# A change to a kernel

A Trainium2 kernel in raw Bass. Each change is traced through the code before it is run; then its result is given, and at the end why.

## The inputs

From the reference program:

~~~python
kernel_name = 'mk_seq_preln_d2_jaxref_r4_fa5cc8'
~~~

The reference program's inputs, by name, type and shape:

~~~text
L0_attn_hidden_states: float32 [16, 512, 256]
L0_attn_w_q: float32 [256, 256]
L0_attn_w_k: float32 [256, 256]
L0_attn_w_v: float32 [256, 256]
L0_attn_w_o: float32 [256, 256]
L0_ffn_fast_b: float32 [16, 16]
L0_ffn_w_fc: float32 [1024, 256]
L0_ffn_w_proj: float32 [256, 1024]
L0_ffn_u: float32 [1024, 16]
L0_ffn_v: float32 [16, 256]
L0_ffn_gate: float32 []
L1_attn_qkv_w: float32 [768, 256]
L1_attn_qkv_b: float32 [768]
L1_attn_out_w: float32 [256, 256]
L1_attn_out_b: float32 [256]
L1_ffn_W_in: float32 [2040, 256]
L1_ffn_b_in: float32 [2040]
L1_ffn_W_out: float32 [256, 2040]
~~~

## The kernel

This version passes the check below. Parts that the changes do not touch are left out, as marked.

~~~python
import concourse.bass as bass
from concourse import mybir
from contextlib import ExitStack
import numpy as np
F32 = mybir.dt.float32
F16 = mybir.dt.float16
ACT = mybir.ActivationFunctionType
ALU = mybir.AluOpType
AX = mybir.AxisListType
P = 128
B, S, D = 16, 512, 256
T = S // P
KD = D // P
H = 16
HD = D // H
HH = P // HD
G = 4
NG = H // G
QSCALE = HD ** -0.5
BLK = 256
F0 = 1024
M0 = F0 // P
PAR, DEPTH = 8, 7
NODES = 2 ** (DEPTH + 1) - 1
INNER = 2 ** DEPTH - 1
LEAVES = NODES - INNER
EPS = 1e-5
RANK = 16
HI, LO = 0, 1
QPART = [HI, HI, LO]
KPART = [HI, LO, HI]
SLOTS = len(QPART)
WS = 64.0
HALF = 64
MROW = SLOTS * HD
NMR = 3 * (S // BLK)
KROWS = MROW + NMR
PAIR = 2
PAIRS = B // PAIR
PHASES = 8
ATT = {0: 0, 1: 1, 4: 2, 5: 3}
NATT = len(ATT)
UNITS = PAIR * M0
TREES = PAIR * PAR
LEAD = 7
ROWS = G * NMR
def build(nc, t, out):
    ctx = ExitStack()
    with ctx:
        def sb(name, shape, dt=F32):
            return ctx.enter_context(nc.sbuf_tensor(name, shape, dt))
        def sem(name):
            return ctx.enter_context(nc.semaphore(name))
# ... lines 54 to 108 left out
        def halves(q):
            return x[q][:].rearrange("p (a b) d -> p a (b d)", a=2)
# ... lines 111 to 120 left out
        ps = ctx.enter_context(nc.psum_tensor("ps", [P, 8, S], F32))
# ... lines 122 to 135 left out
        x_in = [sem(f"x_in{q}") for q in range(PAIR)]
# ... lines 137 to 151 left out
        stack = [sem("stack0"), sem("stack1")]
# ... lines 153 to 157 left out
        mstack = [sem("mstack0"), sem("mstack1")]
# ... lines 159 to 200 left out
        ALL_IN = 16 * (len(loads) - PAIR)
# ... lines 202 to 208 left out
        TERN = 18
        NORM = {0: 0, 1: 1, 2: 2, 4: 3, 3: 4, 5: 5, 6: 6, 7: 7}
        DONE = {0: 0, 2: 1, 1: 2, 3: 3, 4: 4, 5: 5, 6: 6, 7: 7}
        T_BANK = {0: (7, 6), 1: (6, 7), 2: (1, 7), 3: (6, 7), 4: (0, 1), 5: (6, 7), 6: (1, 7), 7: (7, 6)}
        Q_BANK = {0: (6, 7, 6, 7), 1: (7, 7, 7, 7), 4: (0, 1, 6, 7), 5: (7, 7, 7, 7)}
        V_BANK = {0: (6, 7), 1: (7, 7), 4: (0, 1), 5: (7, 7)}
        N_BANK = {0: (7, 7, 7, 7), 1: (7, 0, 1, 7), 4: (7, 7, 7, 7), 5: (7, 6, 7, 6)}
        A_BANK = {0: (7, 0), 1: (0, 1), 4: (7, 0), 5: (7, 6)}
        P_BANK = {0: (1, 0), 1: (7, 6), 4: (1, 0), 5: (7, 6)}
        FFN = {2: 0, 3: 1, 6: 2, 7: 3}
        NFFN = len(FFN)
# ... lines 220 to 224 left out
        def sel_at(a, leaf):
            return bank[leaf if a < TREES - 4 else 6 + leaf]
        @block.sync
        def _(sp):
            for dst, src in loads[:-PAIR]:
                sp.dma_start(dst, src).then_inc(w_in, 16)
            for q in range(PAIR):
                sp.dma_start(*loads[len(loads) - PAIR + q]).then_inc(y_out[q], 16)
            def load(q, wrap):
                sp.dma_start(x[q][:], t["x"][bass.ds(wrap * PAIR + q, 1)].rearrange("o (t p) d -> p (o t) d", p=P)).then_inc(x_in[q], 16)
            load(0, 0)
            load(1, 0)
            sp.wait_ge(w_lo, len(w_parts))
            for half in range(2):
                sp.dma_start(kst[half * HALF + MROW:half * HALF + KROWS].rearrange("p q a s -> p (q a) s"),
                             t["krows"].bitcast(F16).rearrange("r (a s) -> r a s", a=H)).then_inc(krows_in, 16)
            def stack_up(n, ai, c):
                hf, (dst, slots) = c // 2, ((qst, QPART), (kst, KPART))[c % 2]
                for part in (HI, LO):
                    sp.wait_ge((qk_hi, qk_lo)[part], n * 4 + (c + 1))
                    for s in range(SLOTS):
                        if slots[s] == part:
                            for half in range(2):
                                sp.dma_start(dst[half * HALF + s * HD:half * HALF + (s + 1) * HD, ai % 2, hf * G:(hf + 1) * G, :],
                                             parts[half * HALF:(half + 1) * HALF, part, c, :]).then_inc(stack[hf], 16)
            def rows_up(n, ai, g):
                sp.wait_ge(mrow_sb, n * NG + (g + 1))
                for half in range(2):
                    sp.dma_start(qst[half * HALF + MROW:half * HALF + KROWS, ai % 2, 2 * g:2 * g + 2, :],
                                 nrow[half * (ROWS // 2):(half + 1) * (ROWS // 2), g % 2, :]).then_inc(mstack[g % 2], 16)
            def send(b, q):
                sp.wait_ge(x_upd, (b * PHASES + 6 + q) * 2 + 2)
                sp.dma_start(out[bass.ds(b * PAIR + q, 1)].rearrange("o (t p) d -> p (o t) d", p=P),
                             xs[q].rearrange("p a (b d) -> p (a b) d", b=2)).then_inc(y_out[q], 16)
            def replace(b, q):
                sp.wait_ge(ln_h, b * (PHASES * T) + (7 + q) * T)
                sp.dma_start(xs[q], halves(q)).then_inc(x_kept[q], 16)
                sp.wait_ge(x_kept[q], b * 16 + 16)
                load(q, (b + 1) % PAIRS)
            for c in range(4):
                stack_up(0, 0, c)
            rows_up(0, 0, 0)
            with sp.Fori(0, PAIRS) as b:
                for ai in range(NATT):
                    n = b * NATT + ai
                    if ai % 2 == 0:
                        rows_up(n, ai, 1)
                        stack_up(n + 1, ai + 1, 0)
                        stack_up(n + 1, ai + 1, 1)
                        rows_up(n, ai, 2)
                        rows_up(n, ai, 3)
                        stack_up(n + 1, ai + 1, 2)
                        stack_up(n + 1, ai + 1, 3)
                        rows_up(n + 1, ai + 1, 0)
                    else:
                        for g in range(1, NG):
                            rows_up(n, ai, g)
                    if ai == 1:
                        for c in range(4):
                            stack_up(n + 1, ai + 1, c)
                        rows_up(n + 1, ai + 1, 0)
                sp.wait_ge(pv_step, b * (NATT * H) + NATT * H)
                replace(b, 0)
                replace(b, 1)
                n4 = (b + 1) * NATT
                stack_up(n4, 0, 0)
                stack_up(n4, 0, 1)
                send(b, 0)
                stack_up(n4, 0, 2)
                stack_up(n4, 0, 3)
                rows_up(n4, 0, 0)
                send(b, 1)
            for q in range(PAIR):
                sp.wait_ge(y_out[q], 16 * PAIRS + 16)
            for q in range(PAIR):
                sp.wait_ge(x_in[q], 16 * (PAIRS + 1))
                sp.wait_ge(stack[q], (16 * 4 * SLOTS) * (PAIRS * NATT + 1))
            sp.wait_ge(mstack[0], 64 * PAIRS * NATT + 32)
        @block.gpsimd
        def _(pool):
            nc.gpsimd.memset(mhalf[:], -0.5).then_inc(pool_set, 1)
            nc.gpsimd.memset(zero[:], 0.0).then_inc(pool_set, 1)
            pool.wait_ge(pool_set, 2)
            pool.wait_ge(w_in, ALL_IN)
            def rstd_of(b, ph):
                pool.wait_ge(ln_mv, (b * PHASES + NORM[ph]) * 7 + 7)
                nc.gpsimd.tensor_tensor(rstd[:], vpe[:], mhalf[:], ALU.pow).then_inc(ln_rstd, 1)
            def qk_low(n, c):
                pool.wait_ge(qk_sb, n * 4 + (c + 1))
                nc.gpsimd.tensor_tensor(parts[:, LO, c, :], qk[:, c % 2, :], parts[:, HI, c, :], ALU.subtract).then_inc(qk_lo, 1)
            def split_maxima(n, l, g):
                u, k = g % 2, n * (4 * NG) + 4 * g
                pool.wait_ge(max_rd, n * (H * T) + (g + 1) * (G * T))
                a = nmax[:, u] if l == 0 else nmax[:, u, :, 0:1, :].to_broadcast([P, T * 2, 2, 2])
                nc.gpsimd.tensor_tensor(np_[:, u, :, 0], a, zero[:].to_broadcast([P, T * 2, 2, 2]), ALU.add).then_inc(msplit, 1)
                pool.wait_ge(msplit, k + 1)
                nc.gpsimd.tensor_tensor(nres[:, u], a, np_[:, u, :, 0], ALU.subtract).then_inc(msplit, 1)
                pool.wait_ge(msplit, k + 2)
                nc.gpsimd.tensor_tensor(np_[:, u, :, 1], nres[:, u], zero[:].to_broadcast([P, T * 2, 2, 2]), ALU.add).then_inc(msplit, 1)
                pool.wait_ge(msplit, k + 3)
                nc.gpsimd.tensor_tensor(np_[:, u, :, 2], nres[:, u], np_[:, u, :, 1], ALU.subtract).then_inc(msplit, 1)
            def add_bias(b, q):
                pool.wait_ge(ln_h, b * (PHASES * T) + (NORM[4 + q] + 1) * T)
                nc.gpsimd.tensor_tensor(x[q][:], x[q][:], bo[:].rearrange("p (o d) -> p o d", o=1).to_broadcast([P, T, D]),
                                        ALU.add).then_inc(xb_done, 1)
            def square(b, c):
                pool.wait_ge(relu_rd, b * UNITS + (c + 1))
                nc.gpsimd.tensor_tensor(r2[:, c % 4, :], rr[:, c % 4, :], rr[:, c % 4, :], ALU.mult).then_inc(sq, 1)
            def square_low(b, c):
                pool.wait_ge(sq_hi, b * UNITS + (c + 1))
                nc.gpsimd.tensor_tensor(rlo[:, c % M0, :], r2[:, c % 4, :], rhi[:, c % M0, :], ALU.subtract).then_inc(sq_lo, 1)
            def ffn_residual(b, q):
                for half in range(2):
                    pool.wait_ge(scl_mul, (b * PAIR + q) * 2 + (half + 1))
                    nc.gpsimd.tensor_tensor(halves(q)[:, half, :], scaled[:, half, :], halves(q)[:, half, :], ALU.add).then_inc(x_upd, 1)
            def attention_even(b, ph):
                n, l = b * NATT + ATT[ph], ph // 4
                if l:
                    rstd_of(b, 5)
                split_maxima(n, l, 1)
                qk_low(n + 1, 0)
                split_maxima(n, l, 2)
                qk_low(n + 1, 1)
                split_maxima(n, l, 3)
                if l:
                    add_bias(b, 0)
                qk_low(n + 1, 2)
                split_maxima(n + 1, l, 0)
                qk_low(n + 1, 3)
            def attention_odd(b, ph):
                n, l = b * NATT + ATT[ph], ph // 4
                split_maxima(n, l, 1)
                split_maxima(n, l, 2)
                split_maxima(n, l, 3)
                if l:
                    add_bias(b, 1)
                rstd_of(b, ph + 1)
            def leaf_low(b, a):
                for leaf, rows in ((0, INNER), (1, LEAVES)):
                    pool.wait_ge(mhi_sb, b * (2 * TREES) + (2 * a + leaf + 1))
                    nc.gpsimd.tensor_tensor(mlo[0:rows, a % 2, leaf, :], masked[0:rows, a % 2, leaf, :],
                                            mhi[0:rows, a % 2, leaf, :], ALU.subtract).then_inc(mlo_sb, 1)
            rstd_of(0, 0)
            for c in range(4):
                qk_low(0, c)
            split_maxima(0, 0, 0)
            rstd_of(0, 1)
            with pool.Fori(0, PAIRS) as b:
                attention_even(b, 0)
                attention_odd(b, 1)
                for c in range(M0):
                    square(b, c)
                ffn_residual(b, 0)
                rstd_of(b, 4)
                rstd_of(b, 3)
                n2 = b * NATT + 2
                for c in range(4):
                    qk_low(n2, c)
                square(b, 8)
                square(b, 9)
# ... lines 385 to 387 left out
                    square_low(b, c - 1)
                split_maxima(n2, 1, 0)
                square(b, 15)
                square_low(b, 14)
                square_low(b, 15)
                ffn_residual(b, 1)
                attention_even(b, 4)
                attention_odd(b, 5)
                n4 = (b + 1) * NATT
                for a in range(TREES):
                    if a == 5:
                        rstd_of(b, 7)
                    if a == 6:
                        rstd_of(b + 1, 0)
                    if a == 9:
                        qk_low(n4, 0)
                        qk_low(n4, 1)
                    if a == 10:
                        rstd_of(b + 1, 1)
                    if a == 11:
                        qk_low(n4, 2)
                        qk_low(n4, 3)
                    leaf_low(b, a)
                    if a == 14:
                        split_maxima(n4, 0, 0)
        @block.scalar
        def _(act):
            act.wait_ge(w_in, ALL_IN)
            nc.scalar.activation(wabs, raw_fc.rearrange("p k n -> p (k n)"), ACT.Abs).then_inc(abs_done, 1)
            act.wait_ge(mean_ps, 2)
            nc.scalar.activation(wabs, raw_pr.rearrange("p k n -> p (k n)"), ACT.Abs).then_inc(abs_done, 1)
            act.wait_ge(g1_ps, 2)
            nc.scalar.activation(g1, ps[0:RANK, 4:6, :].rearrange("p a s -> p (a s)"), ACT.Copy).then_inc(g1_sb, 1)
            for i, (raw, hi, lo) in enumerate(w_parts):
                if i == len(w_parts) - 1:
                    act.wait_ge(tern, TERN)
                nc.scalar.activation(hi, raw, ACT.Copy, scale=WS).then_inc(w_hi, 1)
            def hT_high(b, ph, k):
                act.wait_ge(hT_ps, (b * PHASES + NORM[ph]) * KD + (k + 1))
                nc.scalar.activation(hT[ph % 2][:, HI, k, :], bank[T_BANK[ph][k]], ACT.Copy).then_inc(hT_hi, 1)
            def qk_read(n, ph, c):
                l = ph // 4
                act.wait_ge(qk_ps, n * 4 + (c + 1))
                scale = (1.0 if c % 2 else QSCALE) / WS
                bias = bqk[:, c:c + 1] if l else 0.0
                src = bank[Q_BANK[ph][c]]
                nc.scalar.activation(parts[:, HI, c, :], src, ACT.Identity, scale=scale, bias=bias).then_inc(qk_hi, 1)
                if c >= 2:
                    act.wait_ge(qk_lo, n * 4 + (c - 1))
                nc.scalar.activation(qk[:, c % 2, :], src, ACT.Identity, scale=scale, bias=bias).then_inc(qk_sb, 1)
            def values(n, ph, j):
                act.wait_ge(v_ps, n * 2 + (j + 1))
                nc.scalar.activation(vn[:, ph % 2, 2 * j:2 * j + 2, :, 0:HD].rearrange("p t a d -> p (t a) d"),
                                     bank[V_BANK[ph][j]].rearrange("p (a d) -> p a d", d=HD), ACT.Copy, scale=1.0 / WS).then_inc(v_sb, 1)
            def row_read(n, g):
                act.wait_ge(mrow_ps, n * NG + (g + 1))
                if g >= 2:
                    act.wait_ge(mstack[g % 2], n * (2 * 32) + 32 * (g // 2))
                nc.scalar.activation(nrow[:, g % 2, :], row_bank[:, 0:S], ACT.Copy).then_inc(mrow_sb, 1)
            def out_read(n, ph, g):
                act.wait_ge(pv_step, n * H + (g + 1) * T)
                nc.scalar.activation(oT[:, group_at(ph, g), :], bank[6], ACT.Copy).then_inc(oT_sb, 1)
            def attn_high(n, ph, k):
                act.wait_ge(aT_ps, n * KD + (k + 1))
                nc.scalar.activation(hT[ph % 2][:, HI, k, :], bank[A_BANK[ph][k]], ACT.Copy).then_inc(aT_hi, 1)
            def exps(b, ph, s, hf):
                n, g = b * NATT + ATT[ph], s // G
                act.wait_ge(exp_ps, n * (2 * H) + (2 * s + hf + 1))
                if ph == 0 and s == 4 and hf == 1:
                    for q in range(PAIR):
                        act.wait_ge(y_out[q], b * 16 + 16)
                nc.scalar.activation(probs[:, g % 2, 2 * hf:2 * hf + 2, s % G, :],
                                     ps[:, 2 + 2 * hf:4 + 2 * hf, :], ACT.Exp).then_inc(exp_rd, 1)
            def attention_even(b, ph):
                n, nxt = b * NATT + ATT[ph], ph + 1
                for s in range(H):
                    exps(b, ph, s, 0)
                    if s % G == 3 and s > 3:
                        out_read(n, ph, s // G - 1)
                    exps(b, ph, s, 1)
                    if s % G == 1:
                        row_read(*((n, (s + 3) // G) if s < 13 else (n + 1, 0)))
                    if s in (1, 2):
                        hT_high(b, nxt, s - 1)
                    if s in (3, 4):
                        qk_read(n + 1, nxt, s - 3)
                    if s in (7, 8) and nxt < 4:
                        values(n + 1, nxt, s - 7)
                    if s in (11, 12):
                        qk_read(n + 1, nxt, s - 9)
            def attention_odd(b, ph):
                n, nxt = b * NATT + ATT[ph], ph + 1
                for s in range(H):
                    exps(b, ph, s, 0)
                    if s == 3:
                        out_read(n - 1, ph - 1, NG - 1)
                    if s % G == 3 and s > 3:
                        out_read(n, ph, s // G - 1)
                    exps(b, ph, s, 1)
                    if s % G == 1 and s < 13:
                        row_read(n, (s + 3) // G)
                    if s in (8, 9):
                        attn_high(n - 1, ph - 1, s - 8)
                    if s == 14:
                        hT_high(b, nxt, 0)
                        hT_high(b, nxt, 1)
            def relu(b, c):
                act.wait_ge(fc_ps, b * UNITS + (c + 1))
                if c >= 4:
                    act.wait_ge(sq, b * UNITS + (c - 3))
                nc.scalar.activation(rr[:, c % 4, :], bank[2 + c % 2], ACT.Relu, scale=1.0 / WS).then_inc(relu_rd, 1)
            def square_high(b, c):
                act.wait_ge(sq, b * UNITS + (c + 1))
                nc.scalar.activation(rhi[:, c % M0, :], r2[:, c % 4, :], ACT.Copy).then_inc(sq_hi, 1)
            hT_high(0, 0, 0)
            hT_high(0, 0, 1)
            qk_read(0, 0, 0)
            qk_read(0, 0, 1)
            values(0, 0, 0)
            values(0, 0, 1)
            qk_read(0, 0, 2)
            qk_read(0, 0, 3)
            row_read(0, 0)
            with act.Fori(0, PAIRS) as b:
                attention_even(b, 0)
                attention_odd(b, 1)
                n1 = b * NATT + 1
                relu(b, 0)
                relu(b, 1)
                square_high(b, 0)
                relu(b, 2)
                square_high(b, 1)
                out_read(n1, 1, NG - 1)
                for c in range(3, M0):
                    relu(b, c)
                    square_high(b, c - 1)
                square_high(b, M0 - 1)
                attn_high(n1, 1, 0)
                attn_high(n1, 1, 1)
                n2 = b * NATT + 2
                hT_high(b, 4, 0)
                hT_high(b, 4, 1)
# ... lines 530 to 541 left out
                square_high(b, 15)
                row_read(n2, 0)
                attention_even(b, 4)
                attention_odd(b, 5)
                n3, n4 = b * NATT + 3, (b + 1) * NATT
                for a in range(TREES):
                    for leaf, rows in ((1, LEAVES), (0, INNER)):
                        if leaf:
                            act.wait_ge(lg_ps, b * (2 * TREES) + (2 * a + 2))
                            if a >= 2:
                                act.wait_ge(masked_sb, b * (2 * TREES) + 2 * (a - 1))
                        else:
                            act.wait_ge(dec_sb, b * TREES + (a + 1))
                        nc.scalar.activation(actv[0:rows, a % 2, leaf, :], bank[2 + leaf][0:rows], ACT.Silu, scale=1.0 / WS,
                                             bias=bin_[0:rows, a % PAR, leaf:leaf + 1]).then_inc(lg_act, 1)
                    if a == 1:
                        out_read(n3, 5, NG - 1)
                    if a == 3:
                        attn_high(n3, 5, 0)
                        attn_high(n3, 5, 1)
                    if a == 6:
                        hT_high(b, 7, 0)
                        hT_high(b, 7, 1)
                    if a == 8:
                        hT_high(b + 1, 0, 0)
                        hT_high(b + 1, 0, 1)
                    if a == 9:
                        qk_read(n4, 0, 0)
                        qk_read(n4, 0, 1)
                    if a == 10:
                        values(n4, 0, 0)
                        values(n4, 0, 1)
                    if a == 11:
                        qk_read(n4, 0, 2)
                        qk_read(n4, 0, 3)
                    for leaf, rows in ((0, INNER), (1, LEAVES)):
                        act.wait_ge(masked_sb, b * (2 * TREES) + (2 * a + leaf + 1))
                        nc.scalar.activation(mhi[0:rows, a % 2, leaf, :], masked[0:rows, a % 2, leaf, :], ACT.Copy).then_inc(mhi_sb, 1)
                row_read(n4, 0)
        @block.vector
        def _(dve):
            dve.wait_ge(w_in, ALL_IN)
            nc.vector.memset(onesf, 1.0 / D).then_inc(ones_set, 1)
            nc.vector.memset(onesp, 1.0 / F0).then_inc(ones_set, 1)
            nc.vector.tensor_scalar_mul(bqk[:, 0:4:2], bqk[:, 0:4:2], QSCALE).then_inc(ones_set, 1)
            nc.vector.tensor_scalar_mul(binw[:], bin_[:], WS).then_inc(ones_set, 1)
            v3 = lambda a, k, w: a[:, 0:k * w].rearrange("p (k n) -> p k n", k=k)
            bc = lambda a, k, w: a[:, 0:w].rearrange("p (o n) -> p o n", o=1).to_broadcast([P, k, w])
            dve.wait_ge(mean_ps, 2)
            nc.vector.tensor_scalar_max(scl, ps[:, 0:2, :].rearrange("p a s -> p (a s)"), 1e-5).then_inc(tern, 1)
            dve.wait_ge(tern, 1)
# ... lines 593 to 629 left out
            def arrived(b, q):
                dve.wait_ge(x_in[q], b * 16 + 16)
                for tt in range(T):
                    stats_of(q, tt)
            def moments(b, ph):
                m = b * PHASES + NORM[ph]
                even, odd = stats[:, :, 0:3], stats[:, :, 3:6]
                dve.wait_ge(ln_stats, m * T + T)
                nc.vector.tensor_tensor(mean[:], even[:, :, 1], odd[:, :, 1], ALU.add).then_inc(ln_mv, 1)
                nc.vector.tensor_tensor(dif[:], even[:, :, 1], odd[:, :, 1], ALU.subtract).then_inc(ln_mv, 1)
                nc.vector.tensor_tensor(vpe[:], even[:, :, 2], odd[:, :, 2], ALU.add).then_inc(ln_mv, 1)
                dve.wait_ge(ln_mv, m * 7 + 3)
                nc.vector.tensor_scalar(mean[:], mean[:], 0.5, None, ALU.mult).then_inc(ln_mv, 1)
                nc.vector.tensor_tensor(dif[:], dif[:], dif[:], ALU.mult).then_inc(ln_mv, 1)
                nc.vector.tensor_scalar(vpe[:], vpe[:], 1.0 / D, EPS, ALU.mult, ALU.add).then_inc(ln_mv, 1)
                dve.wait_ge(ln_mv, m * 7 + 6)
                nc.vector.scalar_tensor_tensor(vpe[:], dif[:], 0.25, vpe[:], ALU.mult, ALU.add).then_inc(ln_mv, 1)
            def normalise(b, ph):
                dve.wait_ge(ln_rstd, b * PHASES + (NORM[ph] + 1))
                for tt in range(T):
                    nc.vector.tensor_scalar(h[:, tt, :], x[ph % 2][:, tt, :], mean[:, tt:tt + 1], rstd[:, tt:tt + 1],
                                            ALU.subtract, ALU.mult).then_inc(ln_h, 1)
            def hT_low(b, ph, k):
                dve.wait_ge(hT_hi, (b * PHASES + NORM[ph]) * KD + (k + 1))
                nc.vector.tensor_tensor(hT[ph % 2][:, LO, k, :], bank[T_BANK[ph][k]], hT[ph % 2][:, HI, k, :], ALU.subtract).then_inc(hT_lo, 1)
            def values(n, ph, j):
                dve.wait_ge(v_ps, n * 2 + (j + 1))
                nc.vector.scalar_tensor_tensor(
                    vn[:, ph % 2, 2 * j:2 * j + 2, :, 0:HD],
                    bank[V_BANK[ph][j]].rearrange("p (t a d) -> p t a d", t=2, d=HD), 1.0 / WS,
                    bv[:].rearrange("p (o a d) -> p o a d", o=1, d=HD).to_broadcast([P, 2, H, HD]), ALU.mult, ALU.add).then_inc(v_sb, 1)
# ... lines 661 to 681 left out
            def attn_residual(b, ph, half):
                q = ph % 2
                dve.wait_ge(proj_ps, (b * NATT + ATT[ph]) * 2 + (half + 1))
                if ph // 4 == 1:
                    dve.wait_ge(xb_done, b * PAIR + (q + 1))
# ... lines 687 to 697 left out
            def tree_residual(b, q):
                dve.wait_ge(x_kept[q], b * 16 + 16)
                for half in range(2):
                    dve.wait_ge(acc_ps, (b * NFFN + 2 + q) * 2 + (half + 1))
                    nc.vector.scalar_tensor_tensor(xs[q][:, half, :], bank[4 + half], 1.0 / WS, xs[q][:, half, :],
                                                   ALU.mult, ALU.add).then_inc(x_upd, 1)
# ... lines 704 to 706 left out
            def attention_even(b, ph):
                n, l, nxt = b * NATT + ATT[ph], ph // 4, ph + 1
                for s in range(H):
                    ahead = (n, l, s + LEAD) if s + LEAD < H else (n + 1, l, s + LEAD - H)
                    maxima(*ahead, (0, 1))
                    if s == 0 and l:
                        stats_after(b, 3, 0)
                        stats_after(b, 3, 1)
                    if s == 1 and l:
                        normalise(b, 5)
                    if s in (2, 3):
                        hT_low(b, nxt, s - 2)
                    if s in (8, 9) and l:
                        values(n + 1, nxt, s - 8)
                    maxima(*ahead, (2, 3))
                    if s == 0 and l:
                        moments(b, 5)
            def attention_odd(b, ph):
                n, l, nxt = b * NATT + ATT[ph], ph // 4, ph + 1
                for s in range(H):
                    if s + LEAD < H:
                        maxima(n, l, s + LEAD, (0, 1))
                    if s in (4, 5):
                        natural(n - 1, ph - 1, s - 4)
                    if s in (7, 8):
                        natural(n - 1, ph - 1, s - 5)
                    if s in (9, 10):
                        attn_low(n - 1, ph - 1, s - 9)
                    if s in (11, 12):
                        attn_residual(b, ph - 1, s - 11)
                        stats_after(b, ph - 1, s - 11)
                    if s == 12:
                        moments(b, nxt)
                        normalise(b, nxt)
                    if s == 15:
                        hT_low(b, nxt, 0)
                        hT_low(b, nxt, 1)
                    if s + LEAD < H:
                        maxima(n, l, s + LEAD, (2, 3))
            arrived(0, 0)
            moments(0, 0)
            normalise(0, 0)
            hT_low(0, 0, 0)
            hT_low(0, 0, 1)
            for e in range(LEAD):
                maxima(0, 0, e, range(T))
            arrived(0, 1)
            moments(0, 1)
            normalise(0, 1)
            with dve.Fori(0, PAIRS) as b:
                attention_even(b, 0)
                attention_odd(b, 1)
                n1 = b * NATT + 1
                square_low(b, 0)
                square_low(b, 1)
                for tt in range(3):
                    natural(n1, 1, tt)
                square_low(b, 2)
                natural(n1, 1, 3)
                for c in range(3, M0):
                    square_low(b, c)
                ffn_scale(b, 0)
# ... lines 769 to 781 left out
                normalise(b, 3)
                n2 = b * NATT + 2
                hT_low(b, 3, 0)
                hT_low(b, 3, 1)
# ... lines 786 to 793 left out
                attention_odd(b, 5)
                n3, n4 = b * NATT + 3, (b + 1) * NATT
                def lead_tiles(i):
                    e, tt = lead[i]
                    maxima(n4, 0, e, (tt, tt + 1))
                for a in range(TREES):
# ... lines 800 to 806 left out
                            natural(n3, 5, tt)
                    if a == 3:
                        attn_low(n3, 5, 0)
                        attn_low(n3, 5, 1)
                    if a == 4:
                        attn_residual(b, 5, 0)
                        stats_after(b, 5, 0)
                        attn_residual(b, 5, 1)
                        stats_after(b, 5, 1)
                    if a == 5:
                        moments(b, 7)
                        normalise(b, 7)
                    if a == 6:
                        hT_low(b, 7, 0)
                        hT_low(b, 7, 1)
                        arrived(b + 1, 0)
                        moments(b + 1, 0)
                    if a == 7:
                        normalise(b + 1, 0)
                    if a == 8:
                        hT_low(b + 1, 0, 0)
                        hT_low(b + 1, 0, 1)
                    if a == 9:
                        tree_residual(b, 0)
                    if a == 10:
                        arrived(b + 1, 1)
                        moments(b + 1, 1)
                    if a == 12:
                        lead_tiles(0)
                    if a > 12:
                        lead_tiles(2 + 3 * (a - 13))
                        lead_tiles(3 + 3 * (a - 13))
                    for leaf, rows in ((0, INNER), (1, LEAVES)):
                        dve.wait_ge(sel_ps, b * (2 * TREES) + (2 * a + leaf + 1))
                        dve.wait_ge(lg_act, b * (2 * TREES) + (2 * a + 2))
                        if a >= 2:
                            dve.wait_ge(mlo_sb, b * (2 * TREES) + (2 * (a - 2) + leaf + 1))
                        nc.vector.scalar_tensor_tensor(
                            masked[0:rows, a % 2, leaf, :], sel_at(a, leaf)[0:rows], thr[0:rows, leaf:leaf + 1],
                            actv[0:rows, a % 2, leaf, :], ALU.is_equal, ALU.mult).then_inc(masked_sb, 1)
                    if a == 10:
                        normalise(b + 1, 1)
                    if a >= 12:
                        lead_tiles(1 + 3 * (a - 12))
                lead_tiles(11)
                tree_residual(b, 1)
                lead_tiles(12)
                lead_tiles(13)
        @block.tensor
        def _(pe):
            mm = nc.tensor.matmul
            pe.wait_ge(w_in, ALL_IN)
            pe.wait_ge(ones_set, 4)
            pe.wait_ge(abs_done, 1)
            for j in range(2):
                for k in range(KD):
                    i = mm(bank[j], onesf, wabs[:, k * F0 + j * S:k * F0 + (j + 1) * S], start=k == 0, stop=k == KD - 1)
                i.then_inc(mean_ps, 1)
            pe.wait_ge(abs_done, 2)
            for k in range(M0):
# ... lines 867 to 878 left out
            PRODUCTS = ((HI, HI), (LO, HI), (HI, LO))
            def by_weight(out_ps, w, col, width, src, arrive=None):
                for k in range(KD):
                    if arrive:
                        arrive(k)
                    for i, (a, c) in enumerate(PRODUCTS):
                        ins = mm(out_ps, w[:, a, k, col:col + width], src[:, c, k, :], start=k + i == 0, stop=k == KD - 1 and i == 2)
                return ins
            def by_token(out_ps, w, tt, src):
# ... lines 888 to 891 left out
            def transposed(b, ph, k):
                m = b * PHASES + NORM[ph]
                pe.wait_ge(ln_h, m * T + T)
                for tt in range(T):
                    i = nc.tensor.transpose(bank[T_BANK[ph][k]][:, tt * P:(tt + 1) * P], h[:, tt, k * P:(k + 1) * P], idf[:])
                i.then_inc(hT_ps, 1)
            def hT_read(b, ph, k):
                pe.wait_ge(hT_hi, (b * PHASES + NORM[ph]) * KD + (k + 1))
                pe.wait_ge(hT_lo, (b * PHASES + NORM[ph]) * KD + (k + 1))
            def qk_unit(n, ph, c, part=None):
                l, out_ps = ph // 4, bank[Q_BANK[ph][c]]
                for k in range(KD):
                    if part in (None, k):
                        for i, (a, d) in enumerate(PRODUCTS):
                            ins = mm(out_ps, (wq, wk)[c % 2][l][:, a, k, c // 2 * P:c // 2 * P + P], hT[ph % 2][:, d, k, :],
                                     start=k + i == 0, stop=k == KD - 1 and i == 2)
                if part in (None, KD - 1):
                    ins.then_inc(qk_ps, 1)
            def v_unit(n, ph, j, part=None):
                l = ph // 4
                for i in range(2):
                    if part in (None, i):
                        ins = by_token(bank[V_BANK[ph][j]][:, i * D:(i + 1) * D], wv[l], 2 * j + i, hT[ph % 2])
                if part in (None, 1):
                    ins.then_inc(v_ps, 1)
            def maxima(n, ai, e, tt, first=True):
                v = T * e + tt
                if first and e % (2 * G) == 0 and tt == 0:
                    pe.wait_ge(stack[e // (2 * G)], n * (16 * 4 * SLOTS) + 16 * 4 * SLOTS)
                if first or v >= 2:
                    pe.wait_ge(max_rd, n * (H * T) + (v - 1))
                lo, hi = e % 2 * HALF, e % 2 * HALF + MROW
                mm(bank[tt % 2], qst[lo:hi, ai % 2, e // 2, tt * P:(tt + 1) * P], kst[lo:hi, ai % 2, e // 2, :],
                   start=True, stop=True).then_inc(max_ps, 1)
            def maxima_rows(n, g):
                pe.wait_ge(msplit, n * (4 * NG) + 4 * (g + 1))
                for tt in range(T):
                    i = nc.tensor.transpose(row_bank[:, tt * P:(tt + 1) * P], npart[:, g % 2, tt, :], idb[:])
                i.then_inc(mrow_ps, 1)
# ... lines 931 to 945 left out
            def natural(n, ph, tt):
                for g in range(NG):
                    i = nc.tensor.transpose(bank[N_BANK[ph][tt]][:, g * P:(g + 1) * P], oT[:, group_at(ph, g), tt * P:(tt + 1) * P], idf[:])
                i.then_inc(nat_ps, 1)
# ... lines 950 to 970 left out
            def attention_even(b, ph):
                ai, nxt = ATT[ph], ph + 1
                n = b * NATT + ai
                for s in range(H):
                    ahead = (n, ai, s + LEAD) if s + LEAD < H else (n + 1, ai + 1, s + LEAD - H)
                    if s % G == 0:
                        g = s // G
                        pe.wait_ge(mstack[g % 2], n * (2 * 32) + 32 * (g // 2 + 1))
                    pair_of_tiles(b, ph, n, ahead, s, 0)
                    if s >= G:
                        weighted(n, ai, s // G - 1, s % G)
                    pair_of_tiles(b, ph, n, ahead, s, 1)
                    if s == 1:
                        maxima_rows(n, 1)
                        transposed(b, nxt, 0)
                    if s == 2:
                        pe.wait_ge(mrow_sb, n * NG + 2)
                        transposed(b, nxt, 1)
                    if s == 3:
                        hT_read(b, nxt, 0)
                        hT_read(b, nxt, 1)
                        qk_unit(n + 1, nxt, 0)
                    if s == 4:
                        pe.wait_ge(qk_sb, (n + 1) * 4 + 1)
                        qk_unit(n + 1, nxt, 1)
                    if s == 5:
                        pe.wait_ge(qk_sb, (n + 1) * 4 + 2)
                        maxima_rows(n, 2)
                    if s == 6:
                        pe.wait_ge(mrow_sb, n * NG + 3)
                        v_unit(n + 1, nxt, 0, 0)
                    if s == 7:
                        v_unit(n + 1, nxt, 0, 1)
                    if s == 8:
                        pe.wait_ge(v_sb, (n + 1) * 2 + 1)
                        v_unit(n + 1, nxt, 1)
                    if s == 9:
                        pe.wait_ge(v_sb, (n + 1) * 2 + 2)
                        maxima_rows(n, 3)
                    if s == 10:
                        pe.wait_ge(mrow_sb, n * NG + 4)
                        qk_unit(n + 1, nxt, 2, 0)
                    if s == 11:
                        qk_unit(n + 1, nxt, 2, 1)
                    if s == 12:
                        pe.wait_ge(qk_sb, (n + 1) * 4 + 3)
                        qk_unit(n + 1, nxt, 3)
                    if s == 13:
                        pe.wait_ge(qk_sb, (n + 1) * 4 + 4)
                        maxima_rows(n + 1, 0)
            def attention_odd(b, ph):
                ai, nxt = ATT[ph], ph + 1
                n = b * NATT + ai
                for s in range(H):
                    ahead = (n, ai, s + LEAD) if s + LEAD < H else None
                    if s % G == 0:
                        g = s // G
                        pe.wait_ge(mstack[g % 2], n * (2 * 32) + 32 * (g // 2 + 1))
                    pair_of_tiles(b, ph, n, ahead, s, 0)
                    if s < G:
# ... lines 1031 to 1103 left out
            def tree_sum(b, a):
                c = a % PAR
                for leaf, rows in ((0, INNER), (1, LEAVES)):
                    pe.wait_ge(mlo_sb, b * (2 * TREES) + (2 * a + leaf + 1))
                    for tt in range(T):
                        for j, (part, w) in enumerate(((mhi, HI), (mhi, LO), (mlo, HI))):
                            i = mm(bank[4 + tt // 2][:, tt % 2 * D:(tt % 2 + 1) * D], part[0:rows, a % 2, leaf, tt * P:(tt + 1) * P],
                                   wout[0:rows, w, c, leaf, :], start=c == 0 and leaf == 0 and j == 0 and tt % 2 == 0,
                                   stop=c == PAR - 1 and leaf == 1 and j == 2, skip_group_check=True)
                        if c == PAR - 1 and leaf == 1 and tt % 2:
                            i.then_inc(acc_ps, 1)
            transposed(0, 0, 0)
# ... lines 1116 to 1123 left out
            v_unit(0, 0, 1)
            pe.wait_ge(v_sb, 1)
            qk_unit(0, 0, 2)
            pe.wait_ge(v_sb, 2)
            qk_unit(0, 0, 3)
            pe.wait_ge(stack[0], 16 * 4 * SLOTS)
            for e in range(LEAD):
                for tt in range(T):
                    maxima(0, 0, e, tt, False)
                if e == 4:
                    pe.wait_ge(qk_sb, 4)
                    maxima_rows(0, 0)
            with pe.Fori(0, PAIRS) as b:
                attention_even(b, 0)
                attention_odd(b, 1)
                n1, n2 = b * NATT + 1, b * NATT + 2
                weighted(n1, 1, NG - 1, 0)
                hidden(b, 0)
                weighted(n1, 1, NG - 1, 1)
                hidden(b, 1)
                weighted(n1, 1, NG - 1, 2)
                hidden(b, 2)
                weighted(n1, 1, NG - 1, 3)
                project(b, 0)
                hidden(b, 3)
# ... lines 1149 to 1189 left out
                lead = [(e, tt) for e in range(LEAD) for tt in (0, 2)]
                def lead_tiles(n, ai, i):
                    e, tt = lead[i]
                    maxima(n, ai, e, tt)
                    maxima(n, ai, e, tt + 1)
# ... lines 1195 to 1219 left out
                pe.wait_ge(qk_sb, n2 * 4 + 4)
                maxima_rows(n2, 0)
                lead_tiles(n2, 2, 12)
                lead_tiles(n2, 2, 13)
                attention_even(b, 4)
                attention_odd(b, 5)
                n3, n4 = b * NATT + 3, (b + 1) * NATT
                weighted(n3, 3, NG - 1, 0)
                for a in range(TREES):
# ... lines 1229 to 1237 left out
                        natural(n3, 5, 1)
                    if a == 3:
                        pe.wait_ge(attn_sb, n3 * T + T)
                        attn_T(n3, 5, 0)
                        attn_T(n3, 5, 1)
                    if a == 4:
                        pe.wait_ge(aT_hi, n3 * KD + KD)
                        pe.wait_ge(aT_lo, n3 * KD + KD)
                        projected(n3, 5, 0)
                    if a == 6:
                        transposed(b, 7, 0)
                        transposed(b, 7, 1)
                    if a == 8:
                        transposed(b + 1, 0, 0)
                        transposed(b + 1, 0, 1)
                    if a == 9:
                        hT_read(b + 1, 0, 0)
                        hT_read(b + 1, 0, 1)
                        qk_unit(n4, 0, 0)
                    if a == 10:
                        pe.wait_ge(qk_sb, n4 * 4 + 1)
                        v_unit(n4, 0, 0)
                    if a == 11:
                        pe.wait_ge(v_sb, n4 * 2 + 1)
                        qk_unit(n4, 0, 2)
                    if a >= 13:
                        lead_tiles(n4, 0, 2 + 3 * (a - 13))
                    if a == PAR + 2:
                        pe.wait_ge(x_upd, (b * PHASES + 6) * 2 + 2)
                    if a >= 2:
                        tree_sum(b, a - 2)
                    if a == 2:
                        pe.wait_ge(attn_sb, n3 * T + 1)
                        natural(n3, 5, 2)
                        pe.wait_ge(attn_sb, n3 * T + 2)
                        natural(n3, 5, 3)
                    if a == 4:
                        projected(n3, 5, 1)
                    if a == 9:
                        qk_unit(n4, 0, 1)
                    if a == 10:
                        pe.wait_ge(qk_sb, n4 * 4 + 2)
                        v_unit(n4, 0, 1)
                    if a == 11:
                        pe.wait_ge(v_sb, n4 * 2 + 2)
                        qk_unit(n4, 0, 3)
                    if a == 12:
                        pe.wait_ge(masked_sb, b * (2 * TREES) + 2 * a)
                        pe.wait_ge(qk_sb, n4 * 4 + 4)
                    if a >= 12:
                        lead_tiles(n4, 0, 0 if a == 12 else 3 + 3 * (a - 13))
                    select(b, a)
                    if a >= 12:
                        lead_tiles(n4, 0, 1 + 3 * (a - 12))
                tree_sum(b, TREES - 2)
                lead_tiles(n4, 0, 11)
                pe.wait_ge(masked_sb, b * (2 * TREES) + 2 * TREES)
                maxima_rows(n4, 0)
                tree_sum(b, TREES - 1)
                lead_tiles(n4, 0, 12)
                lead_tiles(n4, 0, 13)
                pe.wait_ge(x_upd, (b + 1) * (2 * PHASES))
def bits(c):
    return c.astype(np.float16).view(np.uint16)
def constants():
    anc = np.zeros((INNER, NODES), np.float32)
    right = np.zeros(NODES, np.float32)
    for node in range(NODES):
        c = node
        while c:
            parent = (c - 1) // 2
            turn = c - 2 * parent - 1
            anc[parent, node] = 1.0 if turn else -1.0
# ... lines 1311 to 1323 left out
def kernel(**inp):
    import concourse.bacc as _bacc
    from concourse.bass_utils import run_bass_kernel_spmd as _run
    a = {k: np.asarray(v) for k, v in inp.items()}
    qkv_b = a["L1_attn_qkv_b"]
# ... lines 1329 to 1349 left out
    for name, v in data.items():
        arrays[f"in_{name}"] = np.ascontiguousarray(v)
        t[name] = nc.dram_tensor(f"in_{name}", v.shape, mybir.dt.from_np(v.dtype), kind="ExternalInput").ap()
    out = nc.dram_tensor("out_0", (B, S, D), F32, kind="ExternalOutput").ap()
# ... lines 1354 to 1357 left out
~~~

## The check

Each version is built for the chip and then run in the instruction-level simulator with its race detector on. The run must end, and the outputs must be finite and agree with the reference within bounds. A version can fail by a data race, a semaphore race, a deadlock, NaN or inf, wrong values, a read of memory that it has not written, or a refusal by the build. The simulator fills memory that was never written with NaN and refuses most reads of bytes that still belong to an earlier tile.

## Change 1, to the kernel above

~~~diff
--- before.py
+++ after.py
@@ -260,11 +260,13 @@
                 sp.wait_ge(ln_h, b * (PHASES * T) + (7 + q) * T)
                 sp.dma_start(xs[q], halves(q)).then_inc(x_kept[q], 16)
                 sp.wait_ge(x_kept[q], b * 16 + 16)
-                load(q, (b + 1) % PAIRS)
+                if b + 1 < PAIRS:
+                    load(q, b + 1)
             for c in range(4):
                 stack_up(0, 0, c)
             rows_up(0, 0, 0)
-            with sp.Fori(0, PAIRS) as b:
+            for b in range(PAIRS):
+                more = b + 1 < PAIRS
                 for ai in range(NATT):
                     n = b * NATT + ai
                     if ai % 2 == 0:
@@ -287,19 +289,21 @@
                 replace(b, 0)
                 replace(b, 1)
                 n4 = (b + 1) * NATT
-                stack_up(n4, 0, 0)
-                stack_up(n4, 0, 1)
+                if more:
+                    stack_up(n4, 0, 0)
+                    stack_up(n4, 0, 1)
                 send(b, 0)
-                stack_up(n4, 0, 2)
-                stack_up(n4, 0, 3)
-                rows_up(n4, 0, 0)
+                if more:
+                    stack_up(n4, 0, 2)
+                    stack_up(n4, 0, 3)
+                    rows_up(n4, 0, 0)
                 send(b, 1)
             for q in range(PAIR):
                 sp.wait_ge(y_out[q], 16 * PAIRS + 16)
             for q in range(PAIR):
-                sp.wait_ge(x_in[q], 16 * (PAIRS + 1))
-                sp.wait_ge(stack[q], (16 * 4 * SLOTS) * (PAIRS * NATT + 1))
-            sp.wait_ge(mstack[0], 64 * PAIRS * NATT + 32)
+                sp.wait_ge(x_in[q], 16 * PAIRS)
+                sp.wait_ge(stack[q], (16 * 4 * SLOTS) * (PAIRS * NATT))
+            sp.wait_ge(mstack[0], 64 * PAIRS * NATT)
         @block.gpsimd
         def _(pool):
             nc.gpsimd.memset(mhalf[:], -0.5).then_inc(pool_set, 1)
@@ -369,7 +373,8 @@
                 qk_low(0, c)
             split_maxima(0, 0, 0)
             rstd_of(0, 1)
-            with pool.Fori(0, PAIRS) as b:
+            for b in range(PAIRS):
+                more = b + 1 < PAIRS
                 attention_even(b, 0)
                 attention_odd(b, 1)
                 for c in range(M0):
@@ -397,18 +402,18 @@
                 for a in range(TREES):
                     if a == 5:
                         rstd_of(b, 7)
-                    if a == 6:
+                    if more and a == 6:
                         rstd_of(b + 1, 0)
-                    if a == 9:
+                    if more and a == 9:
                         qk_low(n4, 0)
                         qk_low(n4, 1)
-                    if a == 10:
+                    if more and a == 10:
                         rstd_of(b + 1, 1)
-                    if a == 11:
+                    if more and a == 11:
                         qk_low(n4, 2)
                         qk_low(n4, 3)
                     leaf_low(b, a)
-                    if a == 14:
+                    if more and a == 14:
                         split_maxima(n4, 0, 0)
         @block.scalar
         def _(act):
@@ -508,7 +513,8 @@
             qk_read(0, 0, 2)
             qk_read(0, 0, 3)
             row_read(0, 0)
-            with act.Fori(0, PAIRS) as b:
+            for b in range(PAIRS):
+                more = b + 1 < PAIRS
                 attention_even(b, 0)
                 attention_odd(b, 1)
                 n1 = b * NATT + 1
@@ -562,22 +568,23 @@
                     if a == 6:
                         hT_high(b, 7, 0)
                         hT_high(b, 7, 1)
-                    if a == 8:
+                    if more and a == 8:
                         hT_high(b + 1, 0, 0)
                         hT_high(b + 1, 0, 1)
-                    if a == 9:
+                    if more and a == 9:
                         qk_read(n4, 0, 0)
                         qk_read(n4, 0, 1)
-                    if a == 10:
+                    if more and a == 10:
                         values(n4, 0, 0)
                         values(n4, 0, 1)
-                    if a == 11:
+                    if more and a == 11:
                         qk_read(n4, 0, 2)
                         qk_read(n4, 0, 3)
                     for leaf, rows in ((0, INNER), (1, LEAVES)):
                         act.wait_ge(masked_sb, b * (2 * TREES) + (2 * a + leaf + 1))
                         nc.scalar.activation(mhi[0:rows, a % 2, leaf, :], masked[0:rows, a % 2, leaf, :], ACT.Copy).then_inc(mhi_sb, 1)
-                row_read(n4, 0)
+                if more:
+                    row_read(n4, 0)
         @block.vector
         def _(dve):
             dve.wait_ge(w_in, ALL_IN)
@@ -753,7 +760,8 @@
             arrived(0, 1)
             moments(0, 1)
             normalise(0, 1)
-            with dve.Fori(0, PAIRS) as b:
+            for b in range(PAIRS):
+                more = b + 1 < PAIRS
                 attention_even(b, 0)
                 attention_odd(b, 1)
                 n1 = b * NATT + 1
@@ -819,21 +827,22 @@
                     if a == 6:
                         hT_low(b, 7, 0)
                         hT_low(b, 7, 1)
+                    if more and a == 6:
                         arrived(b + 1, 0)
                         moments(b + 1, 0)
-                    if a == 7:
+                    if more and a == 7:
                         normalise(b + 1, 0)
-                    if a == 8:
+                    if more and a == 8:
                         hT_low(b + 1, 0, 0)
                         hT_low(b + 1, 0, 1)
                     if a == 9:
                         tree_residual(b, 0)
-                    if a == 10:
+                    if more and a == 10:
                         arrived(b + 1, 1)
                         moments(b + 1, 1)
-                    if a == 12:
+                    if more and a == 12:
                         lead_tiles(0)
-                    if a > 12:
+                    if more and a > 12:
                         lead_tiles(2 + 3 * (a - 13))
                         lead_tiles(3 + 3 * (a - 13))
                     for leaf, rows in ((0, INNER), (1, LEAVES)):
@@ -844,14 +853,16 @@
                         nc.vector.scalar_tensor_tensor(
                             masked[0:rows, a % 2, leaf, :], sel_at(a, leaf)[0:rows], thr[0:rows, leaf:leaf + 1],
                             actv[0:rows, a % 2, leaf, :], ALU.is_equal, ALU.mult).then_inc(masked_sb, 1)
-                    if a == 10:
+                    if more and a == 10:
                         normalise(b + 1, 1)
-                    if a >= 12:
+                    if more and a >= 12:
                         lead_tiles(1 + 3 * (a - 12))
-                lead_tiles(11)
+                if more:
+                    lead_tiles(11)
                 tree_residual(b, 1)
-                lead_tiles(12)
-                lead_tiles(13)
+                if more:
+                    lead_tiles(12)
+                    lead_tiles(13)
         @block.tensor
         def _(pe):
             mm = nc.tensor.matmul
@@ -1133,7 +1144,8 @@
                 if e == 4:
                     pe.wait_ge(qk_sb, 4)
                     maxima_rows(0, 0)
-            with pe.Fori(0, PAIRS) as b:
+            for b in range(PAIRS):
+                more = b + 1 < PAIRS
                 attention_even(b, 0)
                 attention_odd(b, 1)
                 n1, n2 = b * NATT + 1, b * NATT + 2
@@ -1247,20 +1259,20 @@
                     if a == 6:
                         transposed(b, 7, 0)
                         transposed(b, 7, 1)
-                    if a == 8:
+                    if more and a == 8:
                         transposed(b + 1, 0, 0)
                         transposed(b + 1, 0, 1)
-                    if a == 9:
+                    if more and a == 9:
                         hT_read(b + 1, 0, 0)
                         hT_read(b + 1, 0, 1)
                         qk_unit(n4, 0, 0)
-                    if a == 10:
+                    if more and a == 10:
                         pe.wait_ge(qk_sb, n4 * 4 + 1)
                         v_unit(n4, 0, 0)
-                    if a == 11:
+                    if more and a == 11:
                         pe.wait_ge(v_sb, n4 * 2 + 1)
                         qk_unit(n4, 0, 2)
-                    if a >= 13:
+                    if more and a >= 13:
                         lead_tiles(n4, 0, 2 + 3 * (a - 13))
                     if a == PAR + 2:
                         pe.wait_ge(x_upd, (b * PHASES + 6) * 2 + 2)
@@ -1273,29 +1285,32 @@
                         natural(n3, 5, 3)
                     if a == 4:
                         projected(n3, 5, 1)
-                    if a == 9:
+                    if more and a == 9:
                         qk_unit(n4, 0, 1)
-                    if a == 10:
+                    if more and a == 10:
                         pe.wait_ge(qk_sb, n4 * 4 + 2)
                         v_unit(n4, 0, 1)
-                    if a == 11:
+                    if more and a == 11:
                         pe.wait_ge(v_sb, n4 * 2 + 2)
                         qk_unit(n4, 0, 3)
-                    if a == 12:
+                    if more and a == 12:
                         pe.wait_ge(masked_sb, b * (2 * TREES) + 2 * a)
                         pe.wait_ge(qk_sb, n4 * 4 + 4)
-                    if a >= 12:
+                    if more and a >= 12:
                         lead_tiles(n4, 0, 0 if a == 12 else 3 + 3 * (a - 13))
                     select(b, a)
-                    if a >= 12:
+                    if more and a >= 12:
                         lead_tiles(n4, 0, 1 + 3 * (a - 12))
                 tree_sum(b, TREES - 2)
-                lead_tiles(n4, 0, 11)
+                if more:
+                    lead_tiles(n4, 0, 11)
                 pe.wait_ge(masked_sb, b * (2 * TREES) + 2 * TREES)
-                maxima_rows(n4, 0)
+                if more:
+                    maxima_rows(n4, 0)
                 tree_sum(b, TREES - 1)
-                lead_tiles(n4, 0, 12)
-                lead_tiles(n4, 0, 13)
+                if more:
+                    lead_tiles(n4, 0, 12)
+                    lead_tiles(n4, 0, 13)
                 pe.wait_ge(x_upd, (b + 1) * (2 * PHASES))
 def bits(c):
     return c.astype(np.float16).view(np.uint16)
~~~

### Trace

1. Hunks in order.
 - sync `replace`: `load(q, (b + 1) % PAIRS)` becomes a guarded `load(q, b + 1)`; touches x[q], `x_in`.
 - sync loop: `Fori` becomes a Python `range(PAIRS)`. The stack_up and rows_up calls for n4 are guarded by `more`; touches qst, kst, `stack`, `mstack`.
 - sync tail: three wait targets are lowered.
 - gpsimd: Python loop; rstd_of(b + 1, 0/1), the qk_low calls for n4 and split_maxima(n4, 0, 0) guarded.
 - scalar: Python loop; hT_high(b + 1, 0), qk_read, values and row_read for n4 guarded.
 - vector: Python loop; arrived, moments, normalise and hT_low for b + 1 and every lead_tiles guarded. The a == 6 block is split in two.
 - tensor: Python loop; transposed, hT_read, qk_unit, v_unit, lead_tiles and maxima_rows for n4 guarded. Two waits at a == 12 go inside the guard.

2. Constants: PAIRS = 8, NATT = 4, TREES = 16, PAR = 8, SLOTS = 3. For b = 0..6 `more` is True, so each engine issues what the loop body issued before, with integers in place of loop values. The split a == 6 block keeps its order: hT_low(b, 7, 0/1), then arrived, moments. Only b = 7 differs, with n4 = 32.

3. Do the indices still build? `bass.ds(wrap * PAIR + q, 1)` already took integers in `load(0, 0)`. At b = 6 the load covers row 7·2 + q, at most 15, inside B = 16. `out[bass.ds(b * PAIR + q, 1)]` reaches 15 too. No operand, engine or memory space changes, and `more` is set at the head of every engine's loop before its first use.

4. `x_in`. Each q gets the prologue load plus loads at b = 0..6, so 8 increments of 16 = 128. The tail asks for `16 * PAIRS` = 128. `arrived` waits `b * 16 + 16`: the prologue call asks 16, and arrived(b + 1, q) at b = 6 asks 128. The call at b = 7, which would have asked 144, is guarded. The counts close.

5. `stack`. One attention unit n adds, per hf, two values of c × 3 slots × 2 halves × 16 = 192. Units sent: 0 in the prologue; n + 1 for even ai (1 and 3 of each pair); n + 1 at ai == 1 (unit 2); n4 for b < 7. That makes 32 units, a total of 6144. The tail asks 192·32 = 6144. The largest wait in PE's `maxima` is n = 31: 31·192 + 192 = 6144, reached.

6. `mstack[0]`. Each unit sends rows for g = 0 and g = 2, 32 each, so 64 per unit and 2048 in all. The tail asks 64·8·4 = 2048. PE at n = 31, g = 2 asks 31·64 + 64 = 2048. In the scalar row_read, g = 2 at n = 31 asks 31·64 + 32 = 2016, given by rows_up of unit 31's group 0, which comes from ai == 2 of b = 7 and is not guarded. `y_out` gets 16 from a weight load and 8 × 16 from sends: 144, as the tail asks.

7. Is any producer cut at b = 7 whose consumer remains? The chains for n4:
 - transposed(b + 1, 0) → hT_high / hT_low → hT_read.
 - qk_unit → qk_read → qk_low → stack_up → maxima.
 - PE lead_tiles → DVE lead_tiles → split_maxima → maxima_rows → row_read → rows_up.
 - v_unit → scalar values.
 - arrived → moments → rstd_of → normalise → transposed, for phase 0 of q 0 and phase 1 of q 1.
 Every printed link is guarded. The consumer of normalise(b + 1, 1) is transposed(b, nxt, ·) in attention_even(b, 0) of the following pair, which b = 7 does not have.

8. Do the remaining steps at b = 7 still progress? `replace(7, 0)` waits `ln_h` 7·32 + 28 = 252 and `replace(7, 1)` waits 256. Phases 0 and 1 of pair 7 were normalised in pair 6, and phases 2, 4, 3, 5, 6, 7 follow; the last is normalise(b, 7) at a == 5, unguarded. Its rstd_of(b, 7) stays too. So 256 is reached without b + 1. The copies into xs still run, so tree_residual's `x_kept` wait of 128 is met.

9. tree_residual(7, 0) at DVE a == 9 needs `acc_ps` from PE's tree_sum(b, 7), issued in trip a == 9 before select(b, 9). PE at a == 10 waits `x_upd` (56 + 6)·2 + 2 = 126, given by that residual before DVE's masks of tree 9 finish the trip. PE's last wait is `x_upd` 128, given by tree_residual(b, 1), whose tree_sum(b, 15) precedes it. sync's send waits 126 and 128. No cycle appears.

10. The removed waits: at a == 12 PE no longer waits `masked_sb` 2·12 = 24 or `qk_sb` n4·4 + 4. sel_at puts trees 0..11 in banks 0 and 1, and trees 12..15 in banks 6 and 7. Does select(7, 12) then collide in bank 6 or 7? `qk_sb` covered the reads of Q_BANK[0] = (6, 7, 6, 7), and those matmuls are gone at b = 7; V_BANK[0] = (6, 7) likewise. The `masked_sb` wait freed banks 0 and 1 for lead tiles, which are also gone.

11. What used banks 6 and 7 last at b = 7? T_BANK[7] = (7, 6), written by transposed(b, 7, ·) at a == 6 and read by hT_high and hT_low at a == 6. On DVE that hT_low precedes the masks of tree 6, and on ACT hT_high precedes mhi of tree 6. PE's tree_sum(b, 6) at a == 8 waits `mlo_sb` for tree 6, which follows both through `masked_sb` and `mhi_sb`. Those reads are therefore finished before select(b, 12).

12. A subtler loss: lead tiles also made PE follow `max_rd`. At a == 13, lead_tiles 3 is e = 1, tt = 2, so v = 6, asking 5 reads of unit n4. DVE reaches those only after its masks of tree 12. Did select(b, 13), which reuses banks 6 and 7, depend on that? Trees 1..11 reuse banks 0 and 1 with no lead tiles between, so an ordering with the previous masks must exist there without `max_rd`. Whether it covers a = 13..15 is inside select, which is left out. No printed line shows it missing.

13. Other reuse at b = 7: `masked[a % 2]` waits `mlo_sb` of tree a − 2, and actv waits `masked_sb` 2(a − 1); both are unguarded. The `masked_sb` wait before maxima_rows is kept. mhi of tree a overwrites tree a − 2, but only after the masks of a. PE's tree_sum(b, a − 2) precedes select(b, a) in PE's program, and the Trainium skill's TensorE page says matmuls complete in program order, so the select's completion bounds that read.

14. Does dropping the hardware loop lose an ordering? The loop edge gave no printed semaphore, and cross-engine waits carry the same cumulative values as before. The PSUM page's rule to attach the increment to the producing engine instruction is still kept: every printed `then_inc` stays on the producing instruction.

15. Weighing: totals and guards agree on all five engines, and b < 7 is unchanged. The riskiest place is PE's banks 6 and 7 at a = 12..15 of b = 7. Tree 12 is closed by `pe.wait_ge(mlo_sb, ...)` in tree_sum; trees 13..15 rest on select's unprinted wait. The forecast is a pass.

Verdict before the run: it passes the check (chance of passing: 85 in 100).

### Result

The version passed the check. It also gave the right result on a Trainium2 chip.

## Why change 1 passed

A near version deadlocked:

~~~text
DeadlockException: Deadlock detected!
simulate(): machine quiescent with 23 timeline(s) still parked — deadlock:
  core 0 I-1589: parked on SemWait { wait: SyncWait { sync_type: semaphore, id: 153, ant_name: Some("x_upd"), wait_mode: sem_ge_imm, wait_value: Some(126), wait_reg: None }, receive_overhead_ns: 0 }
  core 0 I-17446: parked on SemWait { wait: SyncWait { sync_type: semaphore, id: 159, ant_name: Some("lg_ps"), wait_mode: sem_ge_imm, wait_value: Some(241), wait_reg: None }, receive_overhead_ns: 11 }
[cut]
~~~

From that version to this one:

~~~diff
--- before.py
+++ after.py
@@ -262,6 +262,5 @@
                 sp.wait_ge(x_kept[q], b * 16 + 16)
                 if b + 1 < PAIRS:
-                    if more:
-                        load(q, b + 1)
+                    load(q, b + 1)
             for c in range(4):
                 stack_up(0, 0, c)
@@ -826,7 +825,8 @@
                         moments(b, 7)
                         normalise(b, 7)
-                    if more and a == 6:
+                    if a == 6:
                         hT_low(b, 7, 0)
                         hT_low(b, 7, 1)
+                    if more and a == 6:
                         arrived(b + 1, 0)
                         moments(b + 1, 0)
~~~

The delicate place is the vector engine's `a == 6` block. It mixed work for the current pair, `hT_low(b, 7, 0)` and `hT_low(b, 7, 1)`, with work for the next, `arrived(b + 1, 0)`. The change splits it: `if a == 6:` keeps the two `hT_low` calls on every pair, and only `if more and a == 6:` drops the rest.

The near version put all four calls under `more`. At b = 7 the two `hT_lo` increments for phase 7 never came. The reader of phase 7's hT stands in left-out lines; likely PE's `hT_read` before tree 8's logits. The message fits: `lg_ps` 241 = 7·32 + 2·8 + 1, the first logits of tree 8, the first tree of q = 1. `x_upd` 126 = (7·8 + 6)·2 + 2 is the wait in `send(7, 0)` and at PE's `a == PAR + 2`. It is met by `tree_residual(b, 0)` at DVE's `a == 9`, which stays out of reach if tree 8 stalls. The printed part of the message does not name the missing `hT_lo`; the second hunk of the diff does, and the first only removes a repeated test of the same condition.

The rule comes from the code: a guard on `more` may drop only increments whose every waiter is dropped too or, as in sync's tail, asks for a lower count. The other totals match: `x_in` 128, `stack` 6144, `mstack[0]` 2048.

The trace in hindsight. Deciding: steps 4 to 9, which match totals and keep phase 7's producers. Step 2 notes the split and step 11 uses `hT_low` at b = 7, but no step asks who waits on phase 7's `hT_lo`, the point where the near version broke. Step 10 is false in "`masked_sb` 2·12 = 24": the dropped wait is `b * (2 * TREES) + 2 * a`, which is 248 at b = 7. Steps 12 and 15 rest on `select`, left out; the pass settles that doubt for the simulator, and the chip run gave the right result.

To carry over. When a last trip's lookahead is guarded off, sort each shared `if` block by the pair its calls serve, and check for every guarded increment that all its waits, on every engine, are guarded or lowered too.
